# A change to a kernel

A Trainium2 kernel in raw Bass. Each change is traced through the code before it is run; then its result is given, and at the end why.

## The inputs

From the reference program:

~~~python
kernel_name = 'mk_vit_tower_d1_tok_img256_r4_731083'
~~~

The reference program's inputs, by name, type and shape:

~~~text
x: float32 [64, 1, 224, 224]
L0_tok_weight: float32 [1600, 64]
L0_tok_bias: float32 [64]
L0_attn_w_qkv: float32 [192, 64]
L0_attn_b_qkv: float32 [192]
L0_attn_w_proj: float32 [64, 64]
L0_attn_b_proj: float32 [64]
L0_attn_scale: float32 []
L0_attn_riem_scale: float32 []
L0_attn_grassman_scale: float32 []
L0_attn_bn_gamma: float32 [24]
L0_attn_bn_beta: float32 [24]
L0_attn_bn_mean: float32 [24]
L0_attn_bn_var: float32 [24]
L0_attn_conv_w: float32 [8, 24]
L0_attn_conv_b: float32 [8]
L0_ffn_router_w1: float32 [64, 32]
L0_ffn_router_b1: float32 [32]
L0_ffn_router_w2: float32 [32, 6]
L0_ffn_router_b2: float32 [6]
L0_ffn_expert_w1: float32 [6, 64, 64]
L0_ffn_expert_b1: float32 [6, 64]
L0_ffn_expert_w2: float32 [6, 64, 64]
L0_ffn_expert_b2: float32 [6, 64]
L0_ffn_expert_w3: float32 [6, 64, 64]
L0_ffn_expert_b3: float32 [6, 64]
~~~

## The kernel

This version passes the check below. Parts that the changes do not touch are left out, as marked.

~~~python
from contextlib import ExitStack
import concourse.bass as bass
from concourse import mybir
B, IMG = 64, 224
PH, PW, SH, SW = 64, 25, 64, 12
NH = (IMG - PH) // SH + 1
NW = (IMG - PW) // SW + 1
N = NH * NW
C, H = 64, 8
D = C // H
E, RH = 6, 32
EPS = 1e-5
PAIRS = B // 2
COLS = PAIRS * N
GROUPS = 4
GP = PAIRS // GROUPS
GN = GP * N
NC4 = 4
NI = 8
QB = (N + NI - 1) // NI
HI = H * NI
QM = (QB + 1) * NI
XW = SW * (NW - 1) + PW + 1
SP = GP // 2
SN = SP * N
STEPS = 2 * GROUPS
STRIPS = SP * NH
PER = NW + 2
PHASES = SW // 2
RAWS, ROWS = 4, 3
PAD = 1600
XG = STRIPS * PER * SW
RG = PHASES * STRIPS * PER
WO = (PW + 1) // 2
TT = 2 * N
T2 = PAIRS // 2
BP = PAIRS // 2
BT = T2 // 2
EW = 2 * E
ROUTE_LOGITS = 3
ROUTE_TOP = ROUTE_LOGITS + 3 + 3 * (E - 1) + 2
ROUTE_ALL = ROUTE_TOP + 9
def _columns():
    at, where = 0, {}
    for name, n in [("tok", WO * C), ("vec", 32),
                    ("ident", 128), ("eye64", 64), ("center", 128), ("avg", 128), ("headmask", H), ("eye8", D * D),
                    ("wq", 128), ("wk", 128), ("wv_a", C), ("wv_b", C),
                    ("conv", 3 * HI), ("wproj", 128), ("wr1", 2 * RH), ("wr2", 2 * E), ("b3", 128), ("erow", EW),
                    ("w1", 3 * 128), ("w2", 3 * 128), ("w3", 3 * C)]:
        where[name] = (at, at + n)
        at += n
    return where, at
COL, NCOLS = _columns()
VEC = {n: i for i, n in enumerate(
# ... lines 55 to 57 left out
def vit_tower_kernel(nc, x, wpack, out):
    f32 = mybir.dt.float32
    f32r = mybir.dt.float32r
    ALU = mybir.AluOpType
    ACT = mybir.ActivationFunctionType
    AX = mybir.AxisListType.X
    ds = bass.ds
    with ExitStack() as ctx:
        def sb(name, shape, dtype=f32):
            return ctx.enter_context(nc.sbuf_tensor(name, shape, dtype))
        PS = ctx.enter_context(nc.psum_tensor("banks", [128, 8 * 512], f32))
        bank = [PS[:, 512 * i:512 * (i + 1)] for i in range(8)]
        def bank_pair(i, rows, n):
            return PS[0:rows, 512 * i:512 * (i + 2)].rearrange("p (r c) -> p r c", r=2)[:, :, 0:n]
        W = sb("weights", [128, NCOLS])
        def w(name, rows=128):
            a, b = COL[name]
            return W[0:rows, a:b]
        def vec(name, rows=128, n=1):
            a = COL["vec"][0] + VEC[name]
            return W[0:rows, a:a + n]
# ... lines 79 to 83 left out
        KBD = sb("kbd", [128, PAIRS * 2 * N])
        VBD = sb("vbd", [128, PAIRS * H * 2 * (D + 1)])
# ... lines 86 to 97 left out
        w1h, w1l = sb("w1_high", [128, 3 * 128], f32r), sb("w1_low", [128, 3 * 128], f32r)
        kbd = KBD[:, :].rearrange("p (a k n) -> p a k n", a=PAIRS, k=2)
        vbd = VBD[:, :].rearrange("p (a h g d) -> p a h g d", a=PAIRS, h=H, g=2)
        def raw(e, half):
            return pixels_sb[0][64 * half:64 * half + 64, (e % RAWS) * XG:(e % RAWS + 1) * XG]
        def phases(e, half):
            a = (2 * (e % ROWS) + half) * RG
            return pixels_sb[1][:, a:a + RG].rearrange("p (u a j) -> p u a j", u=PHASES, a=STRIPS)
        at = [0]
        def part(b, n):
            a = at[0]
            at[0] += n
            assert at[0] <= (RAWS * XG, ROWS * 2 * RG + PAD)[b], at[0]
            return pixels_sb[b][:, a:a + n]
# ... lines 112 to 138 left out
        NR = 2 * E * BT
        rt = [part(1, NR) for _ in range(7)]
        r1 = [part(1, 2 * BT) for _ in range(4)]
        S = {n: ctx.enter_context(nc.semaphore(n)) for n in """
# ... lines 143 to 147 left out
            mstep z_mm bd_done kp_mm kp_done cvec_mm cvec
            qbd_ready dots sq3 mix rmax_s rmaxc_s sub_s exp_s tr_s pt_s av_s rsum_s on_s ot_s o_done
            proj_mm h_attn xc2_done sq2_done cen2_mm var2_mm std2_done rcp2_done xn2_done
            rh_mm rh_done lg_mm lg_done lt_mm route route_exp wt_mm wt_done
# ... lines 152 to 155 left out
        def gcols(g):
            return slice(g * GN, (g + 1) * GN)
        def spread_bank(n, j):
            return bank[(4, 6, 7)[j] if n >= 4 else 4]
        def output_bank(g):
            return bank[0 if g == GROUPS - 1 else 5]
        def x_parts(g, half):
            a = (2 * (g % 2) + half) * GN
            return xhl[:, a:a + GN]
        def slot(buf, g):
            return buf[:, (g % 2) * GN:(g % 2 + 1) * GN]
        def strips_in(queue, e, half):
            if e >= RAWS:
                queue.wait_ge(S[f"even{half}"], e - RAWS + 1)
                queue.wait_ge(S[f"odd{half}"], e - RAWS + 1)
            dst = raw(e, half).rearrange("p (a c) -> p a c", a=STRIPS)
            b0 = half * PAIRS + e * SP
            for i in range(NH):
                src = x[b0:b0 + SP, 0, i * SH:i * SH + PH, 0:XW].rearrange("b r c -> r b c")
                queue.dma_start(dst[:, i:STRIPS:NH, 0:XW], src).then_inc(S[f"pix{half}_{e}"], 16)
        def to_phases(eng, copy, e, half, par):
            eng.wait_ge(S[f"pix{half}_{e}"], 16 * NH)
            eng.wait_ge(S["raw_pads"], 1)
            if e >= ROWS:
                eng.wait_ge(S["embed"], e - ROWS + 1)
            src = raw(e, half).rearrange("p (a j u t) -> p t u a j", a=STRIPS, j=PER, u=PHASES)[:, par]
            copy(phases(e, half)[64 * par:64 * par + 64], src).then_inc(S[("even", "odd")[par] + str(half)], 1)
# ... lines 183 to 199 left out
        def _(pool):
# ... lines 201 to 236 left out
            def block_queries(s, u, wait):
                if wait:
                    pool.wait_ge(S["dots"], s - 1)
                qv = q_sb[:, ds(s * N, QB * NI)].rearrange("p (c i) -> p c i", i=NI)
                pool.tensor_tensor(qbd[u][:, :].rearrange("p (c h i) -> p c h i", c=QB, h=H),
                                   qv.unsqueeze(2).to_broadcast([128, QB, H, NI]),
                                   w("headmask").unsqueeze(1).unsqueeze(3).to_broadcast([128, QB, H, NI]),
                                   ALU.mult).then_inc(S["qbd_ready"], 1)
# ... lines 245 to 258 left out
            pool.wait_ge(S["w1l_done"], 1)
            for s in range(10, PAIRS):
                block_queries(s, s % 2, True)
        def steady(step, lo, hi):
            for s in range(lo, hi):
                step(s, s % 2, True)
        @block.scalar
        def _(act):
            def squares_ln(g, tag=""):
                act.wait_ge(S[f"xc{tag}_done"], g + 1)
                if g >= 2:
                    act.wait_ge(S[f"var{tag}_mm"], g - 1)
                nc.scalar.activation(slot(sq, g), slot(xc, g), ACT.Square).then_inc(S[f"sq{tag}_done"], 1)
            def std_ln(g, first_bank, tag=""):
                act.wait_ge(S[f"var{tag}_mm"], g + 1)
                if g >= 2:
                    act.wait_ge(S[f"xn{tag}_done"], g - 1)
                nc.scalar.activation(slot(rstd, g), bank[first_bank + g % 2][:, 0:GN], ACT.Sqrt,
                                     bias=vec("eps")).then_inc(S[f"std{tag}_done"], 1)
            def act_copy(dst, src):
                return nc.scalar.activation(dst, src, ACT.Copy)
            def shift(e):
                to_phases(act, act_copy, e, 1, 0)
            def gelu(g):
                act.wait_ge(S["embed"], 2 * g + 2)
                nc.scalar.activation(h_sb[:, gcols(g)], bank[g % 2][:, 0:GN], ACT.Gelu,
                                     bias=vec("tok_bias")).then_inc(S["gelu_done"], 1)
            def q_and_k(g):
                act.wait_ge(S["q_mm"], g + 1)
                nc.scalar.activation(q_sb[:, gcols(g)], bank[6][:, 0:GN], ACT.Identity,
                                     bias=vec("bq")).then_inc(S["q_done"], 1)
                act.wait_ge(S["k_mm"], g + 1)
                nc.scalar.activation(k_sb[:, gcols(g)], bank[7][:, 0:GN], ACT.Identity,
                                     bias=vec("bk")).then_inc(S["k_done"], 1)
# ... lines 293 to 295 left out
                    act.wait_ge(S["gram_mm"], t - 1)
                nc.scalar.activation(qk_tok[t % 2][0:N, :], bank[t % 2][0:N, :], ACT.Copy).then_inc(S["qk_tok_done"], 1)
                act.wait_ge(S["v_mm"], t + 1)
                for half in range(2):
                    r = slice(64 * half, 64 * half + N)
                    nc.scalar.activation(vbd[r, 2 * t:2 * t + 2, :, half, 0:D],
                                         bank[2 + t % 2][r, 0:2 * C].rearrange("p (a h d) -> p a h d", a=2, d=D),
                                         ACT.Copy).then_inc(S["v_tok_done"], 1)
            def pivot_roots(b):
                act.wait_ge(S["pivots"], b + 1)
                nc.scalar.activation(small[:, 32:64], small[:, 0:32], ACT.Sqrt).then_inc(S["sqrt_done"], 1)
            def grass_keys(b):
                for g in (2 * b, 2 * b + 1):
                    act.wait_ge(S["kp_mm"], g + 1)
                    nc.scalar.activation(kbd[:, g * GP:(g + 1) * GP, 1, :],
                                         bank[4 + 2 * b + g % 2][:, 0:GN].rearrange("p (a n) -> p a n", n=N),
                                         ACT.Copy).then_inc(S["kp_done"], 1)
            for e in range(RAWS):
                strips_in(act, e, 1)
            act.wait_ge(S["w_embed"], 16)
            nc.scalar.activation(mixc[0:HI, 0:3], vec("var_0", HI, 3), ACT.Sqrt, bias=vec("eps", HI)).then_inc(S["sqv"], 1)
            shift(0)
            strips_in(act, 4, 1)
            shift(1)
            strips_in(act, 5, 1)
            shift(2)
            strips_in(act, 6, 1)
            gelu(0)
            shift(3)
            strips_in(act, 7, 1)
            squares_ln(0)
            shift(4)
            gelu(1)
            std_ln(0, 4)
            squares_ln(1)
            shift(5)
            std_ln(1, 4)
            q_and_k(0)
            shift(6)
            gelu(2)
            shift(7)
            squares_ln(2)
            q_and_k(1)
            act.wait_ge(S["zero_vbd"], 3)
            act.wait_ge(S["zero_tok"], 2)
            for t in range(BT):
                tokens(t)
                if t == 1:
                    std_ln(2, 4)
            pivot_roots(0)
            gelu(3)
            q_and_k(2)
            squares_ln(3)
            tokens(BT)
            tokens(BT + 1)
            std_ln(3, 4)
            for t in range(BT + 2, T2):
                tokens(t)
                if t == BT + 3:
                    q_and_k(3)
                if t == BT + 7:
                    grass_keys(0)
            def squares(s, u, wait):
                if wait:
                    act.wait_ge(S["mix"], s - 1)
                act.wait_ge(S["dots"], s + 1)
                src = bank_pair(0, 128, 8 * N)
                e = er[u][:, 0:8 * N].rearrange("p (g c n) -> p g c n", g=2, n=N)
                r = er[u][:, 8 * N:24 * N].rearrange("p (g c) -> p g c", g=2)
                nc.scalar.activation(e, src.rearrange("p g (c k n) -> p g c k n", k=2, n=N)[:, :, :, 0, :],
                                     ACT.Copy).then_inc(S["sq3"], 1)
                nc.scalar.activation(r, src, ACT.Square).then_inc(S["sq3"], 1)
            def exponentials(s, u, wait):
                act.wait_ge(S["sub_s"], s + 1)
                if wait:
                    act.wait_ge(S["tr_s"], s - 1)
                dst = pr[u][:, :].rearrange("p (c g n) -> p (c g) n", g=2, n=64)[:, :, 0:N]
                nc.scalar.activation(dst, tb[u].rearrange("p (a n) -> p a n", n=N),
                                     ACT.Exp).then_inc(S["exp_s"], 1)
            def heads_out(s):
                act.wait_ge(S["ot_s"], s + 1)
                nc.scalar.activation(n_sb[:, ds(s * N, N)], bank[5][:, 256:256 + N], ACT.Identity,
                                     bias=vec("bv")).then_inc(S["o_done"], 1)
            def step(s, u, steady=False):
                if steady or 2 <= s < PAIRS + 2:
                    exponentials(s - 2, u, steady or s >= 4)
                if steady or s >= 4:
                    heads_out(s - 4)
                if steady or s < PAIRS:
                    squares(s, u, steady or s >= 2)
            def x_high(g):
                act.wait_ge(S["xn2_done"], g + 1)
                if g >= 2:
                    act.wait_ge(S["l1"], 6 * (g - 1))
                for half in range(2):
                    r = slice(64 * half, 64 * half + 64)
                    nc.scalar.activation(x_parts(g, half)[r], q_sb[r, gcols(g)], ACT.Copy).then_inc(S["x_high"], 1)
            def router_hidden(b):
                for g in (2 * b, 2 * b + 1):
                    act.wait_ge(S["rh_mm"], g + 1)
                    nc.scalar.activation(slot(rh, g)[0:2 * RH], bank[6 + g % 2][0:2 * RH, 0:GN], ACT.Relu,
                                         bias=vec("br1", 2 * RH)).then_inc(S["rh_done"], 1)
            def router_logits(b):
                for g in (2 * b, 2 * b + 1):
                    act.wait_ge(S["lg_mm"], g + 1)
                    if g >= 2:
                        act.wait_ge(S["lt_mm"], 1)
                    nc.scalar.activation(slot(lg, g)[0:2 * E], bank[6 + g % 2][0:2 * E, 0:GN], ACT.Identity,
                                         bias=vec("br2", 2 * E)).then_inc(S["lg_done"], 1)
            def router_exp(b, k):
                act.wait_ge(S["route"], b * ROUTE_ALL + (ROUTE_LOGITS, ROUTE_TOP)[k])
                nc.scalar.activation(rt[(1, 5)[k]][0:TT, :], rt[(0, 4)[k]][0:TT, :], ACT.Exp).then_inc(S["route_exp"], 1)
            def weights_out(b):
                for g in (2 * b, 2 * b + 1):
                    act.wait_ge(S["wt_mm"], g + 1)
                    if g >= 2:
                        act.wait_ge(S["third"], 3 * (g - 1))
                    nc.scalar.activation(slot(wt, g), bank[6 + g % 2][0:2 * EW, 0:GN],
                                         ACT.Copy).then_inc(S["wt_done"], 1)
            def expert_part(n, j):
                if j < 3:
                    m = 3 * n + j
                    act.wait_ge(S["l1"], m + 1)
                    if m >= 2:
                        act.wait_ge(S["l2"], m - 1)
                    nc.scalar.activation(h1[m % 2], bank[m % 2][:, 0:GN], ACT.Relu,
                                         bias=vec(f"b1_{j}")).then_inc(S["h1_done"], 1)
                if j >= 1:
                    m = 3 * n + j - 1
                    act.wait_ge(S["l2"], m + 1)
                    if n >= 4:
                        act.wait_ge(S["third"], 3 * (n // 2 - 1))
                    nc.scalar.activation(h2[n % 4][:, (j - 1) * GN:j * GN], bank[2 + m % 2][:, 0:GN], ACT.Relu,
                                         bias=vec(f"b2_{j - 1}")).then_inc(S["h2_done"], 1)
            def tiles_out(g):
                act.wait_ge(S["out_tr"], g + 1)
                nc.scalar.activation(osb[0:TT, g * 8 * C:(g + 1) * 8 * C], output_bank(g)[0:TT, 0:8 * C],
                                     ACT.Copy).then_inc(S["tiles_out"], 1)
            for s in range(6):
                step(s, s % 2)
                if s == 4:
                    pivot_roots(1)
            steady(step, 6, 14)
            grass_keys(1)
            steady(step, 14, 20)
            for s in range(20, PAIRS + 4):
                step(s, s % 2)
                if s == 21:
                    squares_ln(0, "2")
                    squares_ln(1, "2")
                elif s == 22:
                    std_ln(0, 6, "2")
                    std_ln(1, 6, "2")
                elif s == 26:
                    x_high(0)
                    x_high(1)
                    router_hidden(0)
                elif s == 27:
                    router_logits(0)
                elif s == 28:
                    router_exp(0, 0)
                elif s == 30:
                    router_exp(0, 1)
                elif s == 32:
                    weights_out(0)
                elif s == PAIRS + 2:
                    for j in range(4):
                        expert_part(0, j)
            for n in range(1, 8):
                for j in range(4):
                    expert_part(n, j)
                    if (n, j) == (1, 1):
                        squares_ln(2, "2")
                        squares_ln(3, "2")
                    elif (n, j) == (1, 3):
                        std_ln(2, 6, "2")
                        std_ln(3, 6, "2")
                    elif (n, j) == (2, 3):
                        x_high(2)
                        router_hidden(1)
                    elif (n, j) == (3, 2):
                        x_high(3)
                    elif (n, j) in ((3, 1), (5, 1)):
                        tiles_out(n // 2 - 1)
                    elif (n, j) == (3, 0):
                        router_logits(1)
                    elif (n, j) == (4, 0):
                        router_exp(1, 0)
                    elif (n, j) == (4, 3):
                        router_exp(1, 1)
                    elif (n, j) == (6, 0):
                        weights_out(1)
            tiles_out(2)
            tiles_out(3)
        @block.vector
        def _(dve):
            count = {}
            def link(ins, name):
                count[name] = count.get(name, 0) + 1
                ins.then_inc(S[name], 1)
                dve.wait_ge(S[name], count[name])
            def shift(e):
                to_phases(dve, nc.vector.tensor_copy, e, 0, 0)
                to_phases(dve, nc.vector.tensor_copy, e, 0, 1)
            def center(g, first_bank, tag=""):
                dve.wait_ge(S[f"cen{tag}_mm"], g + 1)
                if g >= 2:
                    dve.wait_ge(S[f"xn{tag}_done"], g - 1)
                    dve.wait_ge(S[f"sq{tag}_done"], g - 1)
                nc.vector.tensor_copy(slot(xc, g), bank[first_bank + g % 2][:, 0:GN]).then_inc(S[f"xc{tag}_done"], 1)
            def reciprocal_ln(g, tag="", parts=(0, 1)):
                if parts[0] == 0:
                    dve.wait_ge(S[f"std{tag}_done"], g + 1)
                r = slot(rstd, g)[:, parts[0] * SN:(parts[-1] + 1) * SN]
                nc.vector.reciprocal(r, r).then_inc(S[f"rcp{tag}_done"], len(parts))
            def scale_ln(g, dst, tag=""):
                dve.wait_ge(S[f"rcp{tag}_done"], 2 * (g + 1))
                nc.vector.tensor_tensor(dst[:, gcols(g)], slot(xc, g), slot(rstd, g), ALU.mult).then_inc(S[f"xn{tag}_done"], 1)
            def normalise_ln(g, dst, tag=""):
                reciprocal_ln(g, tag)
                scale_ln(g, dst, tag)
            def gram_blocks(t):
                dve.wait_ge(S["gram_mm"], t + 1)
                gm = gmask[t % 2][:, :].rearrange("p (a h d) -> p a h d", a=4, h=H)
                if t >= 2:
                    dve.wait_ge(S["cgram_done"], t - 1)
                nc.vector.tensor_tensor(gm, bank[6 + t % 2][:, 0:4 * C].rearrange("p (a h d) -> p a h d", a=4, d=D),
# ... lines 523 to 530 left out
            A = aug.rearrange("p (h d c) -> p h d c", h=4, d=D)
# ... lines 532 to 551 left out
            def eliminate(j):
                m = D - 1 - j
                link(nc.vector.reciprocal(rc, A[:, :, j, j]), "elim")
                link(nc.vector.tensor_tensor(lrow[:, :, 0:m], A[:, :, j, j + 1:D],
                                             rc.unsqueeze(2).to_broadcast([128, 4, m]), ALU.mult), "elim")
                tmp = etmp[:, 0:4 * m * 16].rearrange("p (h i c) -> p h i c", h=4, i=m)
                link(nc.vector.tensor_tensor(tmp, lrow[:, :, 0:m].unsqueeze(3).to_broadcast([128, 4, m, 16]),
                                             A[:, :, j:j + 1, j + 1:j + 17].to_broadcast([128, 4, m, 16]), ALU.mult), "elim")
                rows = A[:, :, j + 1:D, j + 1:j + 17]
                link(nc.vector.tensor_tensor(rows, rows, tmp, ALU.subtract), "elim")
            def qr_scale(b):
                diag = aug.rearrange("p (h r) -> p h r", h=4)[:, :, 0:D * 3 * D:3 * D + 1]
                piv = small[:, 0:32].rearrange("p (h d) -> p h d", h=4)
                nc.vector.tensor_copy(piv, diag).then_inc(S["pivots"], 1)
                dve.wait_ge(S["sqrt_done"], b + 1)
                link(nc.vector.reciprocal(small[:, 32:64], small[:, 32:64]), "elim")
                rs = small[:, 32:64].rearrange("p (h d) -> p h d", h=4)
                both = A[:, :, :, D:3 * D]
                link(nc.vector.tensor_tensor(both, both, rs.unsqueeze(3).to_broadcast([128, 4, D, 2 * D]), ALU.mult), "elim")
# ... lines 571 to 585 left out
            def signed_inverse(b):
                link(nc.vector.tensor_scalar(sg, small[:, 96:128], 1.0, None, ALU.add), "lu")
                if b == 1:
                    dve.wait_ge(S["sel_mm"], 1)
                nc.vector.tensor_tensor(linv.rearrange("p (h j c) -> p h j c", h=4, j=D), A[:, :, :, 2 * D:3 * D],
                                        sg.rearrange("p (h d) -> p h d", h=4).unsqueeze(3).to_broadcast([128, 4, D, D]),
                                        ALU.mult).then_inc(S["linv_done"], 1)
            def q_times_k(b):
# ... lines 594 to 596 left out
                J = D // 2
# ... lines 598 to 626 left out
            shift(0)
            shift(1)
            shift(2)
            shift(3)
            center(0, 2)
            shift(4)
            normalise_ln(0, n_sb)
            center(1, 2)
            shift(5)
            dve.wait_ge(S["sqv"], 1)
            dve.wait_ge(S["w_rest"], 16)
            link(nc.vector.reciprocal(mixc[0:HI, 3:6], mixc[0:HI, 0:3]), "prep")
            link(nc.vector.tensor_tensor(mixc[0:HI, 6:9], mixc[0:HI, 3:6], vec("gamma_0", HI, 3), ALU.mult), "prep")
            link(nc.vector.tensor_tensor(mixc[0:HI, 9:12], mixc[0:HI, 6:9], vec("scale_0", HI, 3), ALU.mult), "prep")
            link(nc.vector.tensor_tensor(mixc[0:HI, 12:15], mixc[0:HI, 6:9], vec("mean_0", HI, 3), ALU.mult), "prep")
            link(nc.vector.tensor_tensor(mixc[0:HI, 0:3], vec("beta_0", HI, 3), mixc[0:HI, 12:15], ALU.subtract), "prep")
            normalise_ln(1, n_sb)
            shift(6)
            shift(7)
            center(2, 2)
            for k in range(3):
                cw = w("conv", HI)[:, k * HI:(k + 1) * HI]
                for r in range(2):
                    link(nc.vector.tensor_scalar(convw[r * HI:(r + 1) * HI, k * HI:(k + 1) * HI], cw, mixc[0:HI, 9 + k:10 + k],
                                                 None, ALU.mult), "prep")
            for t in range(BT):
                gram_blocks(t)
                if t == 0:
                    normalise_ln(2, n_sb)
            qr_load(0)
            for j in range(D - 1):
                eliminate(j)
            qr_scale(0)
            signs(0)
            center(3, 2)
            signs(1)
            gram_blocks(BT)
            signs(2)
            signs(3)
            normalise_ln(3, n_sb)
            gram_blocks(BT + 1)
            signs(4)
            gram_blocks(BT + 2)
            signs(5)
            signs(6)
            signs(7)
            dve.wait_ge(S["cvec_mm"], 1)
            link(nc.vector.tensor_tensor(mixc[0:HI, 15:16], bank[4][0:HI, 508:509], vec("conv_b", HI), ALU.add), "cvec")
            link(nc.vector.tensor_copy(mixc[HI:2 * HI, 15:16], mixc[0:HI, 15:16]), "cvec")
            signed_inverse(0)
            gram_blocks(BT + 3)
            q_times_k(0)
            gram_blocks(BT + 4)
            gram_blocks(BT + 5)
            block_m(0)
            gram_blocks(BT + 6)
            gram_blocks(BT + 7)
            cvec = mixc[:, 15:16]
            def keys_out(s, u, wait):
                dve.wait_ge(S["tr_s"], s + 1)
                if wait:
                    dve.wait_ge(S["av_s"], s - 1)
                nc.vector.tensor_copy(pts[u][0:64 + N, :].rearrange("p (h x i) -> p x h i", h=H, i=NI)[:, 0:QB],
                                      bank[4][0:64 + N, 0:QB * HI].rearrange("p (x h i) -> p x h i", x=QB, h=H))\
                    .then_inc(S["pt_s"], 1)
            def row_max(s, u, wait):
                dve.wait_ge(S["mix"], s + 1)
                if wait:
                    dve.wait_ge(S["exp_s"], s - 1)
                a = bank_pair(2, 128, 4 * N).rearrange("p r (a n) -> p r a n", n=N)
                nc.vector.reduce_max(rmax[u].rearrange("p (r a) -> p r a", r=2), a, AX).then_inc(S["rmax_s"], 1)
                dve.wait_ge(S["rmax_s"], s + 1)
                nc.vector.tensor_scalar(rmaxc[u], rmax[u], cvec, None, ALU.add).then_inc(S["rmaxc_s"], 1)
                dve.wait_ge(S["rmaxc_s"], s + 1)
                nc.vector.scalar_tensor_tensor(tb[u].rearrange("p (r a n) -> p r a n", r=2, n=N), a, cvec,
                                               rmaxc[u].rearrange("p (r a) -> p r a", r=2).unsqueeze(3)
                                               .to_broadcast([128, 2, 4, N]),
                                               ALU.add, ALU.subtract).then_inc(S["sub_s"], 1)
            def normalise(s, u, wait):
                dve.wait_ge(S["av_s"], s + 1)
                if wait:
                    dve.wait_ge(S["ot_s"], s - 1)
                o = bank[5][0:64 + N, 0:H * (D + 1)].rearrange("p (h g d) -> p g h d", g=2, d=D + 1)
                rv = rsum[u][0:64 + N, 0:H].rearrange("p (g h) -> p g h", g=2)
                nc.vector.reciprocal(rv, o[:, :, :, D]).then_inc(S["rsum_s"], 1)
                dve.wait_ge(S["rsum_s"], s + 1)
                for k in range(2):
                    r = slice(64 * k, 64 * k + N)
                    nc.vector.tensor_tensor(on[u][r, :].rearrange("p (g k h d) -> p g k h d", g=2, k=2, d=D)[:, :, k],
                                            o[r, :, :, 0:D], rv[r].unsqueeze(3).to_broadcast([N, 2, H // 2, D]),
                                            ALU.mult).then_inc(S["on_s"], 1)
            def step(s, u, steady=False, between=None):
                if steady or 3 <= s < PAIRS + 3:
                    keys_out(s - 3, 1 - u, steady or s >= 5)
                if between is not None:
                    between()
                if steady or 1 <= s < PAIRS + 1:
                    row_max(s - 1, 1 - u, steady or s >= 3)
                if steady or 3 <= s < PAIRS + 3:
                    normalise(s - 3, 1 - u, steady or s >= 5)
            def x_low(g):
                for half in range(2):
                    r, other = slice(64 * half, 64 * half + 64), slice(64 * (1 - half), 64 * (1 - half) + 64)
                    dve.wait_ge(S["x_high"], 2 * g + half + 1)
                    nc.vector.tensor_tensor(x_parts(g, half)[other], q_sb[r, gcols(g)],
                                            x_parts(g, half)[r].bitcast(f32), ALU.subtract).then_inc(S["x_low"], 1)
            def residual(b):
                for g in (2 * b, 2 * b + 1):
                    dve.wait_ge(S["proj_mm"], g + 1)
                    nc.vector.scalar_tensor_tensor(k_sb[:, gcols(g)], bank[6 + g % 2][:, 0:GN], vec("bproj"),
                                                   h_sb[:, gcols(g)], ALU.add, ALU.add).then_inc(S["h_attn"], 1)
            def v3(a):
                return a[0:TT, :].rearrange("p (t e) -> p t e", e=E)
            def bc(a):
                return a[0:TT, :].unsqueeze(2).to_broadcast([TT, 2 * BT, E])
            def link_r(ins):
                link(ins, "route")
            pv, rank, ge = v3(rt[2]), v3(rt[3]), v3(rt[6])
            def route_logits(b):
                lt = bank[6][0:TT, 0:NR].rearrange("p (t e) -> p t e", e=E)
                dve.wait_ge(S["lt_mm"], b + 1)
                link_r(nc.vector.reduce_max(r1[0][0:TT, :], lt, AX))
                link_r(nc.vector.tensor_tensor(v3(rt[0]), lt, bc(r1[0]), ALU.subtract))
                link_r(nc.vector.memset(rt[3][0:TT, :], 0.0))
                assert count["route"] == b * ROUTE_ALL + ROUTE_LOGITS
            def route_rank(b, part):
                if part == 1:
                    return route_top(b)
                dve.wait_ge(S["route_exp"], 2 * b + 1)
                link_r(nc.vector.reduce_sum(r1[1][0:TT, :], v3(rt[1]), AX))
                link_r(nc.vector.reciprocal(r1[1][0:TT, :], r1[1][0:TT, :]))
                link_r(nc.vector.tensor_tensor(v3(rt[2]), v3(rt[1]), bc(r1[1]), ALU.mult))
                rank_shifts(1, 3)
            def rank_shifts(lo, hi):
                for s in range(lo, hi):
                    link_r(nc.vector.tensor_tensor(ge[:, :, s:E], pv[:, :, 0:E - s], pv[:, :, s:E], ALU.is_ge))
                    link_r(nc.vector.tensor_tensor(rank[:, :, s:E], rank[:, :, s:E], ge[:, :, s:E], ALU.add))
                    link_r(nc.vector.scalar_tensor_tensor(rank[:, :, 0:E - s], rank[:, :, 0:E - s], 1.0,
                                                          ge[:, :, s:E], ALU.add, ALU.subtract))
            def route_top(b):
                rank_shifts(3, E)
                link_r(nc.vector.reduce_max(r1[2][0:TT, :], pv, AX))
                link_r(nc.vector.tensor_tensor(v3(rt[4]), pv, bc(r1[2]), ALU.subtract))
                assert count["route"] == b * ROUTE_ALL + ROUTE_TOP
            def route_weights(b):
                link_r(nc.vector.tensor_scalar(rt[3][0:TT, :], rt[3][0:TT, :], 2.0, None, ALU.is_lt))
                dve.wait_ge(S["route_exp"], 2 * b + 2)
                link_r(nc.vector.tensor_tensor(rt[6][0:TT, :], rt[5][0:TT, :], rt[3][0:TT, :], ALU.mult))
                link_r(nc.vector.reduce_sum(r1[3][0:TT, :], v3(rt[6]), AX))
                link_r(nc.vector.reciprocal(r1[0][0:TT, :], r1[3][0:TT, :]))
                link_r(nc.vector.tensor_tensor(v3(rt[0]), v3(rt[6]), bc(r1[0]), ALU.mult))
                dst = whl[0:TT, b * BT * 2 * EW:(b + 1) * BT * 2 * EW].rearrange("p (t k e) -> p t k e", k=2, e=EW)
                wv = rt[0][0:TT, :].rearrange("p (t e) -> p t e", e=EW)
                tv = rt[1][0:TT, :].rearrange("p (t e) -> p t e", e=EW)
                dv = rt[2][0:TT, :].rearrange("p (t e) -> p t e", e=EW)
                link_r(nc.vector.tensor_scalar(tv, wv, 4097.0, None, ALU.mult))
                link_r(nc.vector.tensor_tensor(dv, tv, wv, ALU.subtract))
                link_r(nc.vector.tensor_tensor(dst[:, :, 0, :], tv, dv, ALU.subtract))
                link_r(nc.vector.tensor_tensor(dst[:, :, 1, :], wv, dst[:, :, 0, :], ALU.subtract))
                assert count["route"] == (b + 1) * ROUTE_ALL
            def scale(n, j):
                dve.wait_ge(S["spread"], 3 * n + j + 1)
                dve.wait_ge(S["h2_done"], 3 * n + j + 1)
                a = h2[n % 4][:, j * GN:(j + 1) * GN]
                nc.vector.tensor_tensor(a, a, spread_bank(n, j)[:, 0:GN], ALU.mult).then_inc(S["scaled"], 1)
            def add_residual(g):
                dve.wait_ge(S["third"], 3 * (g + 1))
                if g >= 2:
                    dve.wait_ge(S["out_tr"], g - 1)
                nc.vector.tensor_tensor(outt[g % 2], output_bank(g)[:, 0:GN], k_sb[:, gcols(g)], ALU.add).then_inc(S["outt_done"], 1)
            def factorise(i):
                if i < D - 1:
                    eliminate(i)
                elif i == D - 1:
                    qr_scale(1)
                elif i < 2 * D:
                    signs(i - D)
                else:
                    signed_inverse(1)
            step(0, 0)
            qr_load(1)
# ... lines 808 to 811 left out
            for s in range(1, 14):
# ... lines 813 to 818 left out
                elif s == 12:
                    block_m(1)
            steady(step, 14, 20)
            mid = {23: lambda: reciprocal_ln(0, "2", (1,)), 24: lambda: reciprocal_ln(1, "2", (0,)),
                   25: lambda: reciprocal_ln(1, "2", (1,)), 29: lambda: route_rank(0, 0), 30: lambda: route_rank(0, 1),
                   32: lambda: route_weights(0)}
            for s in range(20, PAIRS + 3):
                step(s, s % 2, False, mid.get(s))
                if s == 20:
# ... lines 828 to 877 left out
        def _(pe):
# ... lines 879 to 894 left out
            def center(g, first_bank, ready, src, tag=""):
                pe.wait_ge(S[ready], g + 1)
                if g >= 2:
                    pe.wait_ge(S[f"xc{tag}_done"], g - 1)
                nc.tensor.matmul(bank[first_bank + g % 2][:, 0:GN], w("center"), src[:, gcols(g)],
                                 start=True, stop=True).then_inc(S[f"cen{tag}_mm"], 1)
            def variance(g, first_bank, tag=""):
                pe.wait_ge(S[f"sq{tag}_done"], g + 1)
                if g >= 2:
                    pe.wait_ge(S[f"std{tag}_done"], g - 1)
                nc.tensor.matmul(bank[first_bank + g % 2][:, 0:GN], w("avg"), slot(sq, g),
                                 start=True, stop=True).then_inc(S[f"var{tag}_mm"], 1)
            def q_and_k(g):
                pe.wait_ge(S["xn_done"], g + 1)
                if g >= 1:
                    pe.wait_ge(S["q_done"], g)
                if g >= 2:
                    pe.wait_ge(S["gmask_done"], BT if g == 2 else BT + 3)
                nc.tensor.matmul(bank[6][:, 0:GN], w("wq"), n_sb[:, gcols(g)], start=True, stop=True).then_inc(S["q_mm"], 1)
                if g >= 1:
                    pe.wait_ge(S["k_done"], g)
                nc.tensor.matmul(bank[7][:, 0:GN], w("wk"), n_sb[:, gcols(g)], start=True, stop=True).then_inc(S["k_mm"], 1)
# ... lines 917 to 942 left out
            def first_tokens(b, t):
                if t == b * BT:
                    pe.wait_ge(S["q_done"], 2 * b + 1)
                    pe.wait_ge(S["k_done"], 2 * b + 1)
                    pe.wait_ge(S["gelu_done"], 3 + b)
                pe.wait_ge(S["xc_done"], 3 + (b if t > b * BT else 0))
                tokens(t)
# ... lines 950 to 961 left out
            def to_rows(dst, src):
                for n in range(D):
                    for r0 in range(0, 128, 32):
                        last = nc.tensor.matmul(dst[r0:r0 + 32, n * 32:(n + 1) * 32], src[:, n * 32:(n + 1) * 32],
                                                ident[:, r0:r0 + 32], start=True, stop=True)
                return last
            def qr_operands(b):
                pe.wait_ge(S["atop_cp"], 2 * b + 2)
                pe.wait_ge(S["std_done"], 3 + b)
                if b == 1:
                    pe.wait_ge(S["gmask_done"], T2)
                to_rows(bank[5 + 2 * b], atop).then_inc(S["atop_mm"], 1)
                pe.wait_ge(S["cgram_done"], (b + 1) * BT)
                to_rows(bank[4 + 2 * b], cgram).then_inc(S["g_mm"], 1)
            def select_q_and_k(b):
                pe.wait_ge(S["linv_done"], b + 1)
                pe.wait_ge(S["cvec"], 2)
                li = linv.rearrange("p (h r) -> p h r", h=4)
                for k in range(2):
                    for jh in range(2):
                        last = nc.tensor.matmul(bank[4 + 2 * b][64 * jh:64 * jh + 64, k * 128:(k + 1) * 128], ident[:, k:128:2],
                                                li[:, :, jh * 32:(jh + 1) * 32], start=True, stop=True)
                last.then_inc(S["sel_mm"], 1)
            def m_to_columns(b):
                pe.wait_ge(S["mstep"], (D // 2 + 3) * (b + 1))
                for c in range(D):
                    for i in range(4):
                        last = nc.tensor.matmul(bank[5 + 2 * b][32 * i:32 * i + 32, c * BP:(c + 1) * BP], mmat[:, c * 32:(c + 1) * 32],
                                                w("eye64")[:, BP * i:BP * (i + 1)], start=True, stop=True)
                last.then_inc(S["z_mm"], 1)
            def grass_keys(b):
                for g in (2 * b, 2 * b + 1):
                    pe.wait_ge(S["bd_done"], 4 * b + 2 * (g % 2) + 2)
                    if g % 2 == 1:
                        pe.wait_ge(S["bd_done"], 4 * b + 4)
                    for a in range(GP):
                        p = g * GP + a
                        i = (g % 2) * GP + a
                        for half in range(2):
                            last = nc.tensor.matmul(bank[4 + 2 * b + g % 2][64 * half:64 * half + 64, a * N:(a + 1) * N],
                                                    bdm[:, i * 128 + 64 * half:i * 128 + 64 * half + 64],
                                                    k_sb[:, p * N:(p + 1) * N], start=True, stop=True)
                    last.then_inc(S["kp_mm"], 1)
# ... lines 1005 to 1015 left out
            embed(4)
            variance(1, 4)
            q_and_k(0)
            embed(5)
            center(2, 2, "gelu_done", h_sb)
            q_and_k(1)
            variance(2, 4)
            first_tokens(0, 0)
            first_tokens(0, 1)
            pe.wait_ge(S["q_done"], 2)
            pe.wait_ge(S["k_done"], 2)
            gram(0)
            tokens_and_grams(0)
            qr_operands(0)
            embed(6)
            embed(7)
            q_and_k(2)
            pe.wait_ge(S["v_tok_done"], 2 * BT)
            center(3, 2, "gelu_done", h_sb)
            first_tokens(1, BT)
            first_tokens(1, BT + 1)
            pe.wait_ge(S["aug_done"], 3)
            variance(3, 4)
            pe.wait_ge(S["q_done"], 3)
            pe.wait_ge(S["k_done"], 3)
            gram(BT)
            pe.wait_ge(S["prep"], 11)
            pe.wait_ge(S["std_done"], 4)
            for k in range(3):
                last = nc.tensor.matmul(bank[4][0:HI, 508:509], w("conv", HI)[:, k * HI:(k + 1) * HI], mixc[0:HI, k:k + 1],
                                        start=(k == 0), stop=(k == 2))
            last.then_inc(S["cvec_mm"], 1)
            tokens_and_grams(1, {BT + 4: select_q_and_k, BT + 6: m_to_columns, BT + 7: grass_keys})
            pe.wait_ge(S["kp_done"], 2)
            pe.wait_ge(S["kbd_k"], GROUPS)
            pe.wait_ge(S["v_tok_done"], 2 * T2)
            pe.wait_ge(S["qk_tok_done"], T2)
            def block_at(c, r):
                x = 4 * r + 2 * (c % 2) + (c // 2 if r == 0 else 1 - c // 2)
                return min(x, QB - 1)
            def all_dots(s, u, wait):
                pe.wait_ge(S["qbd_ready"], s + 1)
                if wait:
                    pe.wait_ge(S["sq3"], 2 * s)
                for c in range(NC4):
                    for r in range(2):
                        x = block_at(c, r)
                        for g in range(2):
                            rows = slice(64 * g, 64 * g + 64)
                            last = nc.tensor.matmul(bank[g][64 * r:64 * r + 64, c * 2 * N:(c + 1) * 2 * N],
                                                    qbd[u][rows, x * HI:(x + 1) * HI], KBD[rows, ds(s * 2 * N, 2 * N)],
                                                    start=True, stop=True)
                last.then_inc(S["dots"], 1)
            def mixing(s, u, wait):
                pe.wait_ge(S["sq3"], 2 * s + 2)
                if wait:
                    pe.wait_ge(S["sub_s"], s)
                e = er[u][:, 0:8 * N].rearrange("p (g c n) -> p c g n", g=2, n=N)
                d = er[u][:, 8 * N:24 * N].rearrange("p (g c k n) -> p k c g n", g=2, k=2, n=N)
                for k in range(3):
                    src = e if k == 0 else d[:, k - 1]
                    for c in range(2):
                        for r in range(2):
                            to = r if c == 0 else 1 - r
                            last = nc.tensor.matmul(bank[2 + r][64 * to:64 * to + 64, 0:4 * N],
                                                    convw[64 * r:64 * r + 64, k * HI:(k + 1) * HI],
                                                    src[64 * r:64 * r + 64, 2 * c:2 * c + 2],
                                                    start=(k == 0), stop=(k == 2))
                last.then_inc(S["mix"], 1)
            def transposes(s, u, wait):
                pe.wait_ge(S["exp_s"], s + 1)
                if wait:
                    pe.wait_ge(S["pt_s"], s)
                for c in range(NC4):
                    last = nc.tensor.transpose(bank[4][0:64 + N, c * 128:(c + 1) * 128], pr[u][:, c * 128:c * 128 + 64 + N],
                                               ident)
                last.then_inc(S["tr_s"], 1)
            def values(s, u, wait):
                pe.wait_ge(S["pt_s"], s + 1)
                if wait:
                    pe.wait_ge(S["on_s"], 2 * s)
                    pe.wait_ge(S["o_done"], s)
                V9 = 2 * (D + 1)
                for j in range(H // 2):
                    for k in range(2):
                        h = k * (H // 2) + j
                        last = nc.tensor.matmul(bank[5][64 * k:64 * k + N, j * V9:(j + 1) * V9],
                                                pts[u][0:64 + N, h * QM:h * QM + N],
                                                VBD[0:64 + N, ds(s * (H * V9) + h * V9, V9)], start=True, stop=True)
                last.then_inc(S["av_s"], 1)
            def out_transposes(s, u, wait):
                pe.wait_ge(S["on_s"], 2 * s + 2)
                nc.tensor.matmul(bank[5][:, 256:256 + N], on[u][0:64 + N, :], w("eye64")[0:64 + N, 0:N],
                                 start=True, stop=True).then_inc(S["ot_s"], 1)
            def step(s, u, steady=False):
                if steady or s < PAIRS:
                    all_dots(s, u, steady or s >= 1)
                if steady or s >= 4:
                    out_transposes(s - 4, u, steady or s >= 5)
                if steady or 3 <= s < PAIRS + 3:
                    transposes(s - 3, 1 - u, steady or s >= 4)
                if steady or 1 <= s < PAIRS + 1:
                    mixing(s - 1, 1 - u, steady or s >= 2)
                if steady or 3 <= s < PAIRS + 3:
                    values(s - 3, 1 - u, steady or s >= 4)
            def project(b):
                pe.wait_ge(S["o_done"], (b + 1) * BP)
                for g in (2 * b, 2 * b + 1):
                    if b == 1:
                        pe.wait_ge(S["wt_done"], 2)
                    nc.tensor.matmul(bank[6 + g % 2][:, 0:GN], w("wproj"), n_sb[:, gcols(g)],
                                     start=True, stop=True).then_inc(S["proj_mm"], 1)
            def center2(b):
                pe.wait_ge(S["h_attn"], 2 * b + 2)
                for g in (2 * b, 2 * b + 1):
                    center(g, 6, "h_attn", k_sb, "2")
            def variance2(b):
                for g in (2 * b, 2 * b + 1):
                    pe.wait_ge(S["xc2_done"], g + 1)
                    variance(g, 6, "2")
            def router_hidden(b):
                for g in (2 * b, 2 * b + 1):
                    pe.wait_ge(S["xn2_done"], g + 1)
                    nc.tensor.matmul(bank[6 + g % 2][0:2 * RH, 0:GN], w("wr1"), q_sb[:, gcols(g)],
                                     start=True, stop=True).then_inc(S["rh_mm"], 1)
            def router_logits(b):
                for g in (2 * b, 2 * b + 1):
                    pe.wait_ge(S["rh_done"], g + 1)
                    nc.tensor.matmul(bank[6 + g % 2][0:2 * E, 0:GN], w("wr2", 2 * RH), slot(rh, g)[0:2 * RH],
                                     start=True, stop=True).then_inc(S["lg_mm"], 1)
            def router_transposes(b):
                pe.wait_ge(S["lg_done"], 2 * b + 2)
                for t in range(BT):
                    last = nc.tensor.transpose(bank[6][0:TT, t * 2 * E:(t + 1) * 2 * E], lg[0:2 * E, t * TT:(t + 1) * TT],
                                               ident[0:2 * E, 0:2 * E])
                last.then_inc(S["lt_mm"], 1)
            def route_weights(b):
                pe.wait_ge(S["route"], (b + 1) * ROUTE_ALL)
                for g in (2 * b, 2 * b + 1):
                    for t in range(4):
                        tt = 4 * g + t
                        last = nc.tensor.transpose(bank[6 + g % 2][0:2 * EW, t * TT:(t + 1) * TT],
                                                   whl[0:TT, tt * 2 * EW:(tt + 1) * 2 * EW], ident[0:TT, 0:TT])
                    last.then_inc(S["wt_mm"], 1)
            def expert_part(n, j):
                g, half = divmod(n, 2)
                if j < 3:
                    m = 3 * n + j
                    if m >= 2:
                        pe.wait_ge(S["h1_done"], m - 1)
                    if j == 0:
                        pe.wait_ge(S["w1l_done"], 1)
                        pe.wait_ge(S["x_low"], 2 * g + half + 1)
                    for k, wk in enumerate((w1h, w1l)):
                        last = nc.tensor.matmul(bank[m % 2][:, 0:GN], wk[:, j * 128:(j + 1) * 128], x_parts(g, half),
                                                start=(k == 0), stop=(k == 1))
                    last.then_inc(S["l1"], 1)
                if j >= 1:
                    m = 3 * n + j - 1
                    pe.wait_ge(S["h1_done"], m + 1)
                    if m >= 2:
                        pe.wait_ge(S["h2_done"], m - 1)
                    nc.tensor.matmul(bank[2 + m % 2][:, 0:GN], w("w2")[:, (j - 1) * 128:j * 128], h1[m % 2],
                                     start=True, stop=True).then_inc(S["l2"], 1)
            def spread(n, j):
                g, half = divmod(n, 2)
                if j == 0:
                    pe.wait_ge(S["wt_done"], 4 if n >= 4 else g + 1)
                    pe.wait_ge(S["erows_done"], 1)
                if n > 4:
                    pe.wait_ge(S["scaled"], 3 * (n - 1) + j + 1)
                elif 3 * n + j > 0:
                    pe.wait_ge(S["scaled"], min(3 * n + j, 12))
                else:
                    pe.wait_ge(S["on_s"], 2 * PAIRS)
                col = (E * half + 2 * j) * C
                nc.tensor.matmul(spread_bank(n, j)[:, 0:GN], erows[:, col:col + 128], slot(wt, g), start=True, stop=True).then_inc(S["spread"], 1)
            def third_layer(g, j):
                if j == 0:
                    if g in (1, 2):
                        pe.wait_ge(S["tiles_out"], g)
                    nc.tensor.matmul(output_bank(g)[:, 0:GN], w("b3", 2 * EW), slot(wt, g).bitcast(f32), start=True, stop=False)
                pe.wait_ge(S["scaled"], 3 * (2 * g + 1) + j + 1)
                for half in range(2):
                    last = nc.tensor.matmul(output_bank(g)[64 * half:64 * half + 64, 0:GN], w("w3")[:, j * C:(j + 1) * C],
                                            h2[(2 * g + half) % 4][:, j * GN:(j + 1) * GN], start=False, stop=(j == 2))
                last.then_inc(S["third"], 1)
            def output_tiles(g):
                pe.wait_ge(S["outt_done"], g + 1)
                for t in range(4):
                    last = nc.tensor.transpose(output_bank(g)[0:TT, t * 2 * C:(t + 1) * 2 * C], outt[g % 2][:, t * TT:(t + 1) * TT], ident)
                last.then_inc(S["out_tr"], 1)
            step(0, 0)
            qr_operands(1)
            for s in range(1, 6):
                step(s, s % 2)
            steady(step, 6, 10)
            step(10, 0, True)
            select_q_and_k(1)
# ... lines 1215 to 1221 left out
            pe.wait_ge(S["kp_done"], 4)
            steady(step, 16, 20)
            after = {20: project, 21: center2, 22: variance2, 26: router_hidden, 27: router_logits, 28: router_transposes,
                     32: route_weights}
            for s in range(20, PAIRS + 4):
                step(s, s % 2)
                if s in after:
                    after[s](0)
                elif s == PAIRS + 2:
                    for j in range(4):
                        expert_part(0, j)
# ... lines 1233 to 1260 left out
def _pack(np, f):
    P = np.zeros((128, NCOLS), np.float32)
    def at(name):
        a, b = COL[name]
        return P[:, a:b]
# ... lines 1266 to 1271 left out
    V = at("vec")
    def rep(a, times):
        return np.concatenate([a] * times)
# ... lines 1275 to 1323 left out
def kernel(**inputs):
# ... lines 1325 to 1331 left out
    x = nc.dram_tensor("in_x_dram", (B, 1, IMG, IMG), f32, kind="ExternalInput").ap()
    wp = nc.dram_tensor("in_w_dram", (128, NCOLS), f32, kind="ExternalInput").ap()
    out = nc.dram_tensor("out_0_dram", (B, N, C), f32, kind="ExternalOutput").ap()
# ... lines 1335 to 1338 left out
~~~

## The check

Each version is built for the chip and then run in the instruction-level simulator with its race detector on. The run must end, and the outputs must be finite and agree with the reference within bounds. A version can fail by a data race, a semaphore race, a deadlock, NaN or inf, wrong values, a read of memory that it has not written, or a refusal by the build. The simulator fills memory that was never written with NaN and refuses most reads of bytes that still belong to an earlier tile. The race detector takes semaphore waits and drains, with what follows from them, as order. Queue order serves between TensorE's matmuls and transposes, except in the row-tile case below; on another engine it does not order a compute instruction's write after an earlier compute instruction's read, whatever the distance. It also counts as data races, when nothing orders them, two engines on one PSUM bank and 32-partition quadrant, reads included; two matmuls from different row tiles of one tiling mode into one bank and quadrant; and two Pool instructions in which different Q7 cores both read or both write the same 16 partitions, the cores being counted from each operand's start partition. A wait on an engine's compute instruction covers its earlier compute instructions. Most reads of SBUF or PSUM bytes last written under another tensor's name are refused, padding included.

## Change 1, to the kernel above

~~~diff
--- before.py
+++ after.py
@@ -374,13 +374,15 @@
                                      ACT.Exp).then_inc(S["exp_s"], 1)
             def heads_out(s):
                 act.wait_ge(S["ot_s"], s + 1)
+                if s + 1 < PAIRS:
+                    act.wait_ge(S["on_s"], 2 * s + 4)
                 nc.scalar.activation(n_sb[:, ds(s * N, N)], bank[5][:, 256:256 + N], ACT.Identity,
                                      bias=vec("bv")).then_inc(S["o_done"], 1)
             def step(s, u, steady=False):
                 if steady or 2 <= s < PAIRS + 2:
                     exponentials(s - 2, u, steady or s >= 4)
-                if steady or s >= 4:
-                    heads_out(s - 4)
+                if steady or s >= 5:
+                    heads_out(s - 5)
                 if steady or s < PAIRS:
                     squares(s, u, steady or s >= 2)
             def x_high(g):
@@ -438,7 +440,7 @@
             steady(step, 6, 14)
             grass_keys(1)
             steady(step, 14, 20)
-            for s in range(20, PAIRS + 4):
+            for s in range(20, PAIRS + 5):
                 step(s, s % 2)
                 if s == 21:
                     squares_ln(0, "2")
@@ -705,7 +707,7 @@
             def normalise(s, u, wait):
                 dve.wait_ge(S["av_s"], s + 1)
                 if wait:
-                    dve.wait_ge(S["ot_s"], s - 1)
+                    dve.wait_ge(S["ot_s"], s)
                 o = bank[5][0:64 + N, 0:H * (D + 1)].rearrange("p (h g d) -> p g h d", g=2, d=D + 1)
                 rv = rsum[u][0:64 + N, 0:H].rearrange("p (g h) -> p g h", g=2)
                 nc.vector.reciprocal(rv, o[:, :, :, D]).then_inc(S["rsum_s"], 1)
@@ -723,7 +725,7 @@
                 if steady or 1 <= s < PAIRS + 1:
                     row_max(s - 1, 1 - u, steady or s >= 3)
                 if steady or 3 <= s < PAIRS + 3:
-                    normalise(s - 3, 1 - u, steady or s >= 5)
+                    normalise(s - 3, 1 - u, steady or s >= 4)
             def x_low(g):
                 for half in range(2):
                     r, other = slice(64 * half, 64 * half + 64), slice(64 * (1 - half), 64 * (1 - half) + 64)
@@ -1094,7 +1096,8 @@
                 pe.wait_ge(S["pt_s"], s + 1)
                 if wait:
                     pe.wait_ge(S["on_s"], 2 * s)
-                    pe.wait_ge(S["o_done"], s)
+                if s >= 2:
+                    pe.wait_ge(S["o_done"], s - 1)
                 V9 = 2 * (D + 1)
                 for j in range(H // 2):
                     for k in range(2):
@@ -1105,19 +1108,21 @@
                 last.then_inc(S["av_s"], 1)
             def out_transposes(s, u, wait):
                 pe.wait_ge(S["on_s"], 2 * s + 2)
+                if s == PAIRS - 1:
+                    pe.wait_ge(S["o_done"], s)
                 nc.tensor.matmul(bank[5][:, 256:256 + N], on[u][0:64 + N, :], w("eye64")[0:64 + N, 0:N],
                                  start=True, stop=True).then_inc(S["ot_s"], 1)
             def step(s, u, steady=False):
                 if steady or s < PAIRS:
                     all_dots(s, u, steady or s >= 1)
-                if steady or s >= 4:
-                    out_transposes(s - 4, u, steady or s >= 5)
                 if steady or 3 <= s < PAIRS + 3:
                     transposes(s - 3, 1 - u, steady or s >= 4)
                 if steady or 1 <= s < PAIRS + 1:
                     mixing(s - 1, 1 - u, steady or s >= 2)
                 if steady or 3 <= s < PAIRS + 3:
                     values(s - 3, 1 - u, steady or s >= 4)
+                if steady or s >= 4:
+                    out_transposes(s - 4, u, steady or s >= 5)
             def project(b):
                 pe.wait_ge(S["o_done"], (b + 1) * BP)
                 for g in (2 * b, 2 * b + 1):
~~~

### Trace

1. The hunks, in order.
   - ACT `heads_out(s)`: a new wait `on_s >= 2*s + 4` when `s + 1 < PAIRS`. The call moves from step s+4 to step s+5. It reads bank 5, columns 256:307, and writes `n_sb`.
   - ACT tail loop: `range(20, PAIRS + 5)`, so a step 36 exists.
   - DVE `normalise`: the wait on `ot_s` goes from s-1 to s, and it starts at step 4 instead of step 5.
   - PE `values`: `o_done >= s` becomes `o_done >= s - 1`, for s >= 2.
   - PE `out_transposes`: a new wait `o_done >= 31` for s = 31.
   - PE `step`: `out_transposes(s - 4)` moves from after `all_dots` to after `values(s - 3)`.

2. Sizes. NH = 3, NW = 17, N = 51, PAIRS = 32. `values` writes bank 5 columns 0:72 on rows 0:51 and 64:115. `out_transposes` writes columns 256:307 on all 128 rows. The columns are disjoint, but the quadrants are shared, so PE, DVE and ACT must take bank 5 in turns.

3. Does anything leave ACT and DVE both reading bank 5? Middle trip, PE step 15: `values(12)`, then `out_transposes(11)`. DVE `normalise(12)` waits `av_s >= 13` and `ot_s >= 12`, so both PE writers have finished. ACT `heads_out(11)` waits `ot_s >= 12` and `on_s >= 26`, the second half of `normalise(12)`. DVE has therefore finished before ACT reads. PE step 16 `values(13)` waits `on_s >= 26` and `o_done >= 12`, which is `heads_out(11)`. The turn order is PE, DVE, ACT, PE, with a semaphore on each edge.

4. First trips. Step 3: `values(0)` runs with no bank 5 wait, and `normalise(0)` waits `av_s >= 1`. Step 4: `values(1)` waits `on_s >= 2`, so `normalise(0)` is done. It has no `o_done` wait, but ACT has read no attention result yet. ACT's earlier bank 5 reads in `grass_keys(0)` are closed by PE's `kp_done >= 2` before the loop. `out_transposes(0)` follows. `normalise(1)` now has `wait` true at step 4 and waits `ot_s >= 1`. ACT step 5 `heads_out(0)` waits `ot_s >= 1` and `on_s >= 4`. PE step 5 `values(2)` waits `on_s >= 4` and `o_done >= 1`. The chain is whole from its first link.

5. Last trips. PE step 34: `values(31)` waits `on_s >= 62` and `o_done >= 30`, then `out_transposes(30)`. DVE step 34 `normalise(31)` waits `av_s >= 32` and `ot_s >= 31`, giving `on_s` = 64. ACT step 35 `heads_out(30)` waits `on_s >= 64`, exactly the final count. PE step 35 `out_transposes(31)` has no `values` ahead of it; its added `o_done >= 31` keeps it behind `heads_out(30)`. ACT step 36 `heads_out(31)` waits `ot_s >= 32` only, and `on_s >= 64` was already waited for. Without the extended range this head would be missing; with it `o_done` reaches 32.

6. Can the swapped PE order damage `values` results? `out_transposes(s)` with `start=True` lands after `values(s+1)` and before those sums are read. The Trainium skill's page on PSUM says that `first_mm` clears bits and not data. Every matmul here is a single `start=True, stop=True` group, so no open accumulation is lost. Both kinds contract over rows 0:115 from row 0, so no second row tile enters bank 5.

7. Buffers `on[u]` and `rsum[u]`. `normalise(14)` rewrites `on[0]`, last read by `out_transposes(12)`, and its wait `ot_s >= 14` covers that and more. `rsum[0]` was read by `normalise(12)` on DVE itself, where queue order is not enough. `ot_s >= 14` means `out_transposes(13)` ended, and that waited `on_s >= 28`, past both halves of `normalise(12)`. The operand parity holds: step t hands `u` to pair t-4 and `1 - u` to pair t-3.

8. Is there a cycle between the three queues? At step t, ACT `heads_out(t-5)` needs `out_transposes(t-5)` from PE step t-1 and `normalise(t-4)` from DVE step t-1. PE `values(t-3)` needs `heads_out(t-5)` from ACT step t, which stands before `squares(t)` and after `exponentials(t-2)`. That exponential needs `row_max(t-2)` of DVE step t-1 and `transposes(t-4)` of PE step t-1. DVE `normalise(t-3)` needs PE step t only. Each of these edges goes to an earlier step or forward within one step in the order ACT heads, PE values and transpose, DVE normalise. No loop forms.

9. Work inserted between steps. After step 4 ACT stops in `pivot_roots(1)`. Which DVE step supplies `pivots` is in lines left out. DVE steps up to 4 need nothing from ACT step 5: `values(1)` has lost its `o_done` wait and `out_transposes(0)` needs only `on_s >= 2`. PE step 5 `values(2)` needs ACT step 5, and it did before as well (`o_done >= 2` from `heads_out(1)` at step 5). The same holds at ACT `grass_keys(1)` after step 13: PE step 14 needed ACT step 14 in both versions. The DVE `between` calls stand ahead of `row_max`, on which the exponentials already depended; nothing stands between `row_max` and `normalise`. So the new ACT dependence on `normalise` meets no inserted DVE work.

10. Users of `o_done` outside. `project(0)` follows PE step 20 and waits `o_done >= 16`. `heads_out(15)` is now in ACT step 20, needing `ot_s >= 16` from PE step 19 and `on_s >= 34` from DVE step 19. ACT reaches it before `squares_ln(0, "2")` after step 21, so there is no wait in reverse. `project(1)`'s call is in lines left out; its printed wait `o_done >= 32` is met by ACT step 36.

11. The expert section. ACT and PE both run `expert_part(0, j)` after step 34, before step 35. Those parts use banks 0 to 3 and wait only on each other and on router results, so PE reaches `out_transposes(31)` and ACT reaches `heads_out(30)`. Could `third_layer(0, 0)` overwrite bank 5 before `heads_out(31)` reads it? Its first matmul has no printed `o_done` wait. ACT issues `heads_out(31)` before `expert_part(1, 0)`, the same relative place as before, so any later wait on ACT's `expert_part(1, 0)` covers it. The exact PE call order is left out, but no printed edge there is weakened.

12. Semaphore races: `on_s` is raised by DVE alone, `ot_s` by PE alone, `o_done` by ACT alone. The added waits are monotone thresholds. Steady loops use Python integers, so the comparisons `s >= 2` and `s == PAIRS - 1` are settled at build. No operand or allocation changes.

13. Weighing. No fault was found. The riskiest new access is ACT's delayed read of bank 5 while the following pair's sums are there. It is closed by `act.wait_ge(S["on_s"], 2 * s + 4)` on the DVE side and by `pe.wait_ge(S["o_done"], s - 1)` on the PE side, with the special wait for pair 31. The residual doubt lies in the unseen PE tail. The forecast is a pass.

Verdict before the run: it passes the check (chance of passing: 93 in 100).

### Result

The version passed the check. It also gave the right result on a Trainium2 chip.

## Why change 1 passed

A near version failed with a data race:

~~~text
PsumBankConflict: PSUM bank conflict (core 0): PE WRITE(banks) and the earlier Activation READ(banks) both use PSUM bank 5, partitions 0-31, and nothing orders them: the earlier instruction is Activation instruction #256 and engine PE is only synchronized with Activation instructions through #254.
Prior Instruction I-813 : ACT Activation wait:S[on_s]>=64 out=[dt.float32@normed_set+1530:[[1632, 128], [1, 51]]] in=[dt.float32@banks_set+2816:[[4096, 128], [1, 51]], dt.float32@weights_set+835:[[3264, 128], [1, 1]], 1, 0] func=ActivationFunctionType.Identity  update:S[o_done]++1
[cut]
~~~

From that version to this one:

~~~diff
--- before.py
+++ after.py
@@ -1109,4 +1109,6 @@
             def out_transposes(s, u, wait):
                 pe.wait_ge(S["on_s"], 2 * s + 2)
+                if s == PAIRS - 1:
+                    pe.wait_ge(S["o_done"], s)
                 nc.tensor.matmul(bank[5][:, 256:256 + N], on[u][0:64 + N, :], w("eye64")[0:64 + N, 0:N],
                                  start=True, stop=True).then_inc(S["ot_s"], 1)
~~~

Rule, from the message: PE may not write a PSUM bank and 32-partition quadrant that an unordered ACT read uses. The Trainium skill's page on PSUM also calls this a hardware error.

For most pairs, `values` enters bank 5 first and waits `o_done >= s - 1`. That also protects the later `out_transposes` on the same queue. The easiest place to break is step 35, where `values` has ended. `values(31)`, in step 34, waited only for `o_done >= 30`, which is `heads_out(29)`. At step 35 both `out_transposes(31)` and `heads_out(30)` are released by `on_s >= 64` and use bank 5, columns 256:307.

The near version lacks `pe.wait_ge(S["o_done"], s)` for `s == PAIRS - 1`. Its message names the ACT read with `S[on_s]>=64`, output offset 1530 = 30 × 51 and input offset 2816 = 5 × 512 + 256, which is `heads_out(30)`. PE is ordered only through ACT #254, and the read is #256. The PE instruction is not named in the printed message; it is likely `out_transposes(31)`, the write the added line guards. With `o_done >= 31` that write waits for `heads_out(30)`. The passing version ran correctly on a chip; the near version on a chip is not run.

The trace in hindsight. The forecast was right. Step 5 decided it: it saw that `out_transposes(31)` has no `values` ahead of it and that `o_done >= 31` keeps it behind `heads_out(30)`. The near version's message confirms that.

Step 11 is false where it says the expert parts "wait only on each other and on router results". The printed waits are on `l1`, `l2`, `h1_done`, `h2_done`, `w1l_done` and `x_low`, none of them a router result. For `expert_part(0, j)`, no `third` wait applies.

Step 9 left the source of `pivots` open, and steps 10, 11 and 13 left the unseen PE tail open. The pass shows no fault there in the simulator; it does not show those lines.

To carry over. When a read of a shared PSUM bank is delayed by one pipeline step and its order rests on another instruction's wait, check the draining steps where that instruction no longer runs and see which wait then orders the remaining write.
